# A change to a kernel

A Trainium2 kernel in raw Bass. Each change is traced through the code before it is run; then its result is given, and at the end why.

## The inputs

The reference program's inputs, by name, type and shape:

~~~text
x: float32 [1, 256, 256]
ctx_1024: float32 [1, 4096, 256]
fside_BxSxS2_0: float32 [1, 256, 4096]
mask_BxSxS2_ik1: int32 [1, 256, 4096]
mask_Bx1xS2_bf1: bool [1, 1, 4096]
L0_xattn_wq_k: float32 [256, 256]
L0_xattn_wq_b: float32 [256]
L0_xattn_wk_k: float32 [256, 256]
L0_xattn_wk_b: float32 [256]
L0_xattn_wv_k: float32 [256, 256]
L0_xattn_wv_b: float32 [256]
L0_xattn_wo_k: float32 [256, 256]
L0_xattn_wo_b: float32 [256]
L0_attn_Wq: float32 [256, 256]
L0_attn_Wk: float32 [256, 256]
L0_attn_Wv: float32 [256, 256]
L0_attn_Wo: float32 [256, 256]
L0_ffn_router_w: float32 [256, 8]
L0_ffn_router_b: float32 [8]
L0_ffn_expert_w: float32 [8, 256, 256]
L0_ffn_expert_b: float32 [8, 256]
L1_xattn_wq_kernel: float32 [256, 256]
L1_xattn_wq_bias: float32 [256]
L1_xattn_wk_kernel: float32 [256, 256]
L1_xattn_wk_bias: float32 [256]
L1_xattn_wv_kernel: float32 [256, 256]
L1_xattn_wv_bias: float32 [256]
L1_xattn_wo_kernel: float32 [256, 256]
L1_xattn_wo_bias: float32 [256]
L1_attn_g: float32 [1, 1, 256]
L1_attn_b: float32 [1, 1, 256]
L1_attn_w_qkv: float32 [256, 3072]
L1_attn_w_out: float32 [1024, 256]
L1_attn_b_out: float32 [256]
L1_ffn_Wg: float32 [8, 256]
L1_ffn_W1: float32 [8, 512, 256]
L1_ffn_W2: float32 [8, 256, 512]
L1_ffn_W3: float32 [8, 512, 256]
L2_xattn_Wk: float32 [256, 256]
L2_xattn_bk: float32 [256]
L2_xattn_Wv: float32 [256, 256]
L2_xattn_bv: float32 [256]
L2_xattn_Wq: float32 [256, 256]
L2_xattn_bq: float32 [256]
L2_xattn_Wo: float32 [256, 256]
L2_xattn_bo: float32 [256]
L2_attn_W1: float32 [256, 256]
L2_attn_b1: float32 [256]
L2_attn_W2: float32 [256, 256]
L2_attn_b2: float32 [256]
L2_attn_W3: float32 [256, 256]
L2_attn_b3: float32 [256]
L2_attn_W4: float32 [256, 256]
L2_attn_b4: float32 [256]
L2_ffn_Wg: float32 [8, 256, 256]
L2_ffn_Wu: float32 [8, 256, 256]
L2_ffn_Wd: float32 [8, 256, 256]
L2_ffn_Wr: float32 [256, 8]
L2_ffn_temperature: float32 [1]
L3_xattn_Wq: float32 [256, 256]
L3_xattn_bq: float32 [256]
L3_xattn_Wk: float32 [256, 256]
L3_xattn_bk: float32 [256]
L3_xattn_Wv: float32 [256, 256]
L3_xattn_bv: float32 [256]
L3_xattn_Wo: float32 [256, 256]
L3_xattn_bo: float32 [256]
L3_attn_gamma: float32 [256]
L3_attn_beta: float32 [256]
L3_attn_Wg: float32 [256, 256]
L3_attn_bg: float32 [256]
L3_attn_Wc: float32 [256, 256]
L3_attn_bc: float32 [256]
L3_ffn_w1: float32 [256, 1024]
L3_ffn_b1: float32 [1024]
L3_ffn_w2: float32 [1024, 256]
L3_ffn_b2: float32 [256]
~~~

## The kernel

This version passes the check below. Parts that the changes do not touch are left out, as marked.

~~~python
import math
from contextlib import ExitStack
import concourse.bass as bass
from concourse import mybir
F32 = mybir.dt.float32
BF16 = mybir.dt.bfloat16
I32 = mybir.dt.int32
U32 = mybir.dt.uint32
U8 = mybir.dt.uint8
ALU = mybir.AluOpType
ACT = mybir.ActivationFunctionType
AX = mybir.AxisListType
P = 128
D = 256
NT = 256
QT = NT // P
CT = D // P
KEYS = 4096
KT = KEYS // P
H = 16
HD = D // H
LAYERS = 4
CHUNK = 512
NCHUNK = KEYS // CHUNK
GROUP = 4
NGROUP = KT // GROUP
UNROLL = 4
Q_SCALE = float(HD) ** -0.5
KEYED = 2
SHIELDED = 1
NORM_FILL, FOLD_FILL, TOP_FILL = 16, 6, 28
SOFTMAX_FILL, SCAN_FILL = 12, 12
NEG = -(2.0 ** 100)
E = 8
EPS = 1e-5
PARTS_BESIDE = [3, 2, 2]
PAIRS = [(k, q) for k, n in enumerate(PARTS_BESIDE) for q in range(n)]
R_MAX = 96
R_MASK = R_MAX + 3
ROW_AT = [HD * i for i in range(6)] + [R_MASK + 1]
R_ALL = R_MASK + 1 + HD
K_DONE = 16 * len(PAIRS)
# ... lines 43 to 48 stand in the diff
class Sems:
    def __init__(self, nc, ctx, prefix):
        self.nc, self.prefix, self.made = nc, prefix, {}
        ctx.callback(self.clear)
    def clear(self):
        for sem in self.made.values():
            self.nc.sync.sem_clear(sem)
            self.nc.release_semaphore(sem)
    def __call__(self, name):
        if name not in self.made:
            self.made[name] = self.nc.alloc_semaphore(f"{self.prefix}_{name}")
        return self.made[name]
class Chain:
    def __init__(self, eng, sem):
        self.eng, self.sem, self.n = eng, sem, 0
    def __call__(self, ins):
        self.n += 1
        ins.then_inc(self.sem, 1)
        self.eng.wait_ge(self.sem, self.n)
def wait_apart(eng, sem, value, least):
    value = value if isinstance(value, int) else eng.to_reg(value)
    eng.wait_ge(sem, least)
    eng.wait_ge(sem, value)
class Count:
    def __init__(self):
        self.n = 0
    def next(self):
        self.n += 1
        return self.n - 1
class Core:
    pass
class Stage:
    def __init__(self, S):
        self.S = S
        self.on_sync = self.on_tensor = self.on_scalar = self.on_vector = self.on_gpsimd = lambda eng: None
    def sync(self, f):
        self.on_sync = f
    def tensor(self, f):
        self.on_tensor = f
    def scalar(self, f):
        self.on_scalar = f
    def vector(self, f):
        self.on_vector = f
    def gpsimd(self, f):
        self.on_gpsimd = f
def run_in_turn(nc, first, second, third):
    with nc.Block() as block:
        @block.sync
        def _(sp):
            first.on_sync(sp)
            second.on_sync(sp)
            third.on_sync(sp)
        @block.tensor
        def _(pe):
            first.on_tensor(pe)
            second.on_tensor(pe)
            third.on_tensor(pe)
        @block.scalar
        def _(act):
            first.on_scalar(act)
            second.on_scalar(act)
            third.on_scalar(act)
        @block.vector
        def _(dve):
            first.on_vector(dve)
            second.on_vector(dve)
            third.on_vector(dve)
        @block.gpsimd
        def _(pool):
            first.on_gpsimd(pool)
            second.on_gpsimd(pool)
            third.on_gpsimd(pool)
def norm_dve(c, dve, S, src, dst, n=0):
    for t in range(QT):
        dve.bn_stats(c.stats[:, t, :], src[:, t, :]).then_inc(S("norm_stats"), 1)
    dve.wait_ge(S("norm_stats"), QT * (n + 1))
    for t in range(QT):
        dve.bn_aggr(c.moments[:, t, :], c.stats[:, t, :]).then_inc(S("norm_moments"), 1)
    dve.wait_ge(S("norm_moments"), QT * (n + 1))
    dve.tensor_scalar(c.var[:, :], c.moments[:, :, 1], EPS, None, ALU.add).then_inc(S("norm_var"), 1)
# ... lines 129 to 132 left out
def norm_pool(c, pool, S, n=0):
# ... lines 134 to 136 left out
    for ct in range(CT):
        for t in range(QT):
            ins = pe.transpose(c.ps[:, bank, ct * NT + t * P:ct * NT + (t + 1) * P],
                               src[:, t, ct * P:(ct + 1) * P], c.ident[:, :])
    ins.then_inc(S(name), 1)
def keep_warm(c, pe, n, bank=7):
    for _ in range(n):
        pe.matmul(c.ps[:, bank, :], c.identb[:, :], c.idle[:, :], start=True, stop=True)
def by_tokens_pe(c, pe, out, srcT, w, bias, n_ct=CT):
    for t in range(QT):
        if bias is not None:
            pe.matmul(out[t], c.ones[0:1, 0:P], bias, start=True, stop=False)
        for ct in range(n_ct):
            ins = pe.matmul(out[t], srcT[:, ct, t * P:(t + 1) * P], w[:, ct, :],
                            start=(ct == 0 and bias is None), stop=(ct == n_ct - 1))
    return ins
def add_stream_dve(c, dve, S, bank):
    dve.tensor_tensor(c.x[:, :, :], c.ps[:, bank, :].rearrange("p (t d) -> p t d", t=QT), c.x[:, :, :],
                      ALU.add).then_inc(S("x_added"), 1)
    dve.wait_ge(S("x_added"), 1)
class Operands:
    def __init__(self, c, ctx):
        self.c = c
        self.kop = ctx.enter_context(c.nc.sbuf_tensor("kop", [P, UNROLL, KEYS], BF16))
        self.vraw = ctx.enter_context(c.nc.sbuf_tensor("vraw", [P, UNROLL, KT * HD], F32))
        self.S = Sems(c.nc, ctx, "ops")
    def load_piece(self, eng, l, h, piece):
        u = h % UNROLL
        if piece < len(PAIRS):
            at = ROW_AT[piece]
            eng.dma_start(self.kop[at:at + HD, u, :], self.c.kparts[l, PAIRS[piece][0], HD * h:HD * (h + 1), :])\
               .then_inc(self.S(f"k_loaded{u}"), 16)
        if piece == len(PAIRS):
            eng.dma_start(self.vraw[:, u, :].rearrange("p (n x) -> p n x", n=V_UNITS),
                          self.c.vals[l, :, :].rearrange("p (n h x) -> p n h x", n=V_UNITS, h=H)[:, :, h, :])\
               .then_inc(self.S(f"v_loaded{u}"), 16)
    def load(self, eng, l, h):
        for piece in range(len(PAIRS) + 1):
            self.load_piece(eng, l, h, piece)
    def load_first(self, eng, l):
        for h in range(UNROLL):
            self.load(eng, l, h)
    def load_q(self, eng, sem, heads, pieces):
        for rows, at in pieces:
            eng.dma_start(self.c.qop[at:at + rows.stop - rows.start, heads, :], self.c.qparts[rows, heads, :])\
               .then_inc(sem, 16)
class QueryParts:
    def __init__(self, c, l, rest, qp):
        self.c, self.l, self.rest, self.qp = c, l, rest, qp
    def half(self, tile, mt):
        return tile[:, mt * NT:(mt + 1) * NT]
    def project(self, pe, S, banks):
        c = self.c
        for mt in range(CT):
            for ct in range(CT):
                ins = pe.matmul(c.ps[:, banks[mt], 0:NT], c.wq[:, ct, mt * P:(mt + 1) * P], c.xT[:, ct, :],
                                start=(ct == 0), stop=(ct == CT - 1))
            ins.then_inc(S("q_psum"), 1)
    def first_and_second(self, act, S, banks):
        c = self.c
        for mt in range(CT):
            act.wait_ge(S("q_psum"), mt + 1)
            act.activation(self.half(self.qp[:, 0, :], mt), c.ps[:, banks[mt], 0:NT], ACT.Identity,
                           bias=c.bq[:, self.l, mt:mt + 1]).then_inc(S("q_part0"), 1)
        for mt in range(CT):
            act.wait_ge(S("q_rested"), mt + 1)
            act.activation(self.half(self.qp[:, 1, :], mt), self.half(self.rest, mt), ACT.Copy).then_inc(S("q_part1"), 1)
    def rest_and_third(self, dve, S, banks):
        c = self.c
        for mt in range(CT):
            dve.wait_ge(S("q_part0"), mt + 1)
            dve.scalar_tensor_tensor(out=self.half(self.rest, mt), in0=c.ps[:, banks[mt], 0:NT],
                                     scalar=c.bq[:, self.l, mt:mt + 1], in1=self.half(self.qp[:, 0, :], mt),
                                     op0=ALU.add, op1=ALU.subtract).then_inc(S("q_rested"), 1)
        for mt in range(CT):
            dve.wait_ge(S("q_part1"), mt + 1)
            dve.tensor_tensor(self.half(self.qp[:, 2, :], mt), self.half(self.rest, mt), self.half(self.qp[:, 1, :], mt),
                              ALU.subtract).then_inc(S("q_part2"), 1)
    def store(self, sp, S):
        for part in range(3):
# ... lines 217 to 222 stand in the diff
        self.c.ops.load_q(eng, self.c.ops.S("q_first"), slice(0, UNROLL), Q_BESIDE[2 * half:2 * half + 2])
    def load_rest(self, sp):
        self.c.ops.load_q(sp, self.c.ops.S("q_rest"), slice(UNROLL, H), Q_BESIDE)
def project_context(c):
    nc = c.nc
    NK = CT * NCHUNK
    NV, VSLOTS = V_UNITS, 2
    VB = KT // NV
    PIECE = CHUNK
    PIECES = 2 * QT * KEYS // LAYERS // PIECE
    FIND_AT = 5
    SLOTS, RESTS = 5, 2
    EARLY = 4
    K_BANKS, V_BANKS = (0, 1, 4, 5), (2, 3, 6, 7)
    X_BANK, Q_BANKS = 2, (3, 6)
    units = [(l, n) for l in range(LAYERS) for n in range(NK)]
    units_by = lambda slot, u: 16 * len([i for i in range(u) if i % VSLOTS == slot])
    stored_by = lambda slot, u: 16 * len([i for i in range(u) if i % SLOTS == slot])
    with ExitStack() as ctx:
        S = Sems(nc, ctx, "kv")
        sb = lambda name, shape, dt: ctx.enter_context(nc.sbuf_tensor(name, shape, dt))
        vst = sb("vst", [P, VSLOTS, H, VB, HD], F32)
        ctxT = sb("ctxT", [P, CT, KEYS], F32)
        wk = sb("wk", [P, CT, D], F32)
        wv = sb("wv", [P, CT, D], F32)
        bk = sb("bk", [P, LAYERS, CT], F32)
        bv = sb("bv", [P, 2, D], F32)
        kp = sb("kp", [P, SLOTS, 3, CHUNK], BF16)
        rest = sb("rest", [P, RESTS, CHUNK], F32)
        raw = sb("raw", [P, 2, PIECE], I32)
        q = QueryParts(c, 0, c.gT[:, KT - 2:KT, :].rearrange("p k q -> p (k q)"),
                       c.neg_k[:, KT - 6:KT, :].rearrange("p (s t) q -> p s (t q)", s=3))
        block = ctx.enter_context(nc.Block())
        ctx_v = c.a["ctxT"].rearrange("(t p) k -> p t k", p=P)
        vout = c.vals.rearrange("l p (n h k e) -> l p n h k e", n=NV, h=H, k=VB)
        key_pieces = [m for b in (1, 0) for m in range(KT // 2) if m // 2 % 2 == b]
        def mask_piece(l, i):
            raw_i, n = raw[:, i % 2, :], PIECES * l + i
            if n < 2 * PIECES:
                t, at = n % QT, PIECE * (n // QT)
                cols = slice(at, at + PIECE)
                return c.a["mask"][t * P:(t + 1) * P, cols], raw_i, c.neg_q[:, t, cols]
            first = PIECE // NT * key_pieces[n - 2 * PIECES]
            tiles_k = slice(first, first + PIECE // NT)
            return (c.a["maskT"].rearrange("(k p) q -> p k q", p=P)[:, tiles_k, :],
                    raw_i.rearrange("p (k q) -> p k q", q=NT), c.neg_k[:, tiles_k, :])
        def factor_groups(l):
            return [g for b in (1, 0) for g in range(NGROUP) if g % 2 == b][2 * l:2 * l + 2]
        blind = c.xn[:, 0, :]
        best_seen = c.xn[:, 1, 0:QT * 4].rearrange("p (t i) -> p t i", t=QT)
        most_seen, blind_q = c.xn[:, 1, 16:16 + QT], c.xn[:, 1, 32:32 + QT]
        kept = c.att[:, :, :]
        @block.sync
        def _(sp):
            def load_ctx(j):
                sp.dma_start(ctxT[:, :, j * CHUNK:(j + 1) * CHUNK], ctx_v[:, :, j * CHUNK:(j + 1) * CHUNK])\
                  .then_inc(S(f"ctx_loaded{j}"), 16)
            load_ctx(0)
            sp.dma_start(c.x[:, :, :], c.a["x"].rearrange("(t p) d -> p t d", p=P)).then_inc(S("x_loaded"), 16)
            sp.dma_start(c.bq[:, :, :], c.a["bq4"]).then_inc(S("bias_loaded"), 16)
            sp.dma_start(c.wq[:, :, :], c.a["wq4"][0, :, :].rearrange("(t p) n -> p t n", p=P)).then_inc(S("wq_loaded"), 16)
            for j in range(1, NCHUNK):
                load_ctx(j)
            for l in range(LAYERS):
                for n in range(NK):
                    u = NK * l + n
                    sp.wait_ge(S("k_split"), u + 1)
                    sp.dma_start(c.kparts[l, :, (n // NCHUNK) * P:(n // NCHUNK + 1) * P,
                                          (n % NCHUNK) * CHUNK:(n % NCHUNK + 1) * CHUNK]
                                 .rearrange("s p k -> p s k"), kp[:, u % SLOTS, :, :]).then_inc(S(f"k_stored{u % SLOTS}"), 16)
                    if l == 2 and n == NK - 2:
                        sp.wait_ge(S("blind_found"), 1)
                        for t in range(QT):
                            sp.dma_start(c.blind_row[t * P:(t + 1) * P, :], blind_q[:, t:t + 1]).then_inc(S("blind_stored"), 16)
                    if u == EARLY:
                        q.store(sp, S)
                    if u == 2 * EARLY:
                        q.load_half(sp, S, 0)
                        q.load_half(sp, S, 1)
                        q.load_rest(sp)
                    if l >= 2:
                        for i in range(2):
                            c.ops.load_piece(sp, 0, 2 * (l - 2) + n // (NK // 2), 2 * (n % (NK // 2)) + i)
                for n in range(NV):
                    b = NV * l + n
                    sp.wait_ge(S("v_staged"), KT * l + VB * (n + 1))
                    sp.dma_start(vout[l, :, n, :, :, :], vst[:, b % VSLOTS, :, :, :])\
                      .then_inc(c.ops.S(f"v_stored{b % VSLOTS}"), 16)
# ... lines 311 to 313 left out
                if l == 1:
                    for slot in range(SLOTS):
                        sp.wait_ge(S(f"k_stored{slot}"), stored_by(slot, NK))
                    for slot in range(VSLOTS):
                        sp.wait_ge(c.ops.S(f"v_stored{slot}"), units_by(slot, NV))
                    sp.wait_ge(S("kop_ones"), UNROLL)
# ... lines 320 to 413 left out
        def _(dve):
            dve.memset(c.qop[96:P, :, :], 0.0).then_inc(S("qop_set"), 1)
# ... lines 416 to 449 left out
            for l in range(LAYERS):
# ... lines 451 to 465 left out
                for k in range(KT):
                    v, b = KT * l + k, NV * l + k // VB
                    dve.wait_ge(S("v_psum"), v + 1)
                    if k % VB == 0 and b >= VSLOTS:
                        dve.wait_ge(c.ops.S(f"v_stored{b % VSLOTS}"), 16 * (b // VSLOTS))
                    dve.tensor_tensor(vst[:, b % VSLOTS, :, k % VB, :],
                                      c.ps[:, V_BANKS[v % 4], 0:D].rearrange("p (h e) -> p h e", h=H),
                                      bv[:, l % 2, :].rearrange("p (h e) -> p h e", h=H), ALU.add).then_inc(S("v_staged"), 1)
        @block.gpsimd
        def _(pool):
            pool.memset(c.minus_half[:, :], -0.5).then_inc(S("half_filled"), 1)
            for tile in (c.ident, c.identb):
                pool.memset(tile[:, :], 0.0).then_inc(S("filled"), 1)
            pool.wait_ge(S("filled"), 2)
            for tile in (c.ident, c.identb):
                pool.affine_select(out=tile[:, :], in_=tile[:, :], compare_op=ALU.not_equal, fill=1.0, base=0,
                                   pattern=[[-1, P]], channel_multiplier=1).then_inc(S("placed"), 1)
            pool.wait_ge(S("half_filled"), 1)
            norm_pool(c, pool, S)
            pool.wait_ge(S("wq_loaded"), 16)
            pool.tensor_scalar(c.wq[:, :, :], c.wq[:, :, :], Q_SCALE, None, ALU.mult).then_inc(S("wq_scaled"), 1)
            def third(u):
                pool.wait_ge(S("k_second"), u + 1)
                pool.tensor_tensor(kp[:, u % SLOTS, 2, :], rest[:, u % RESTS, :], kp[:, u % SLOTS, 1, :], ALU.subtract)\
                    .then_inc(S("k_split"), 1)
            for l in range(LAYERS):
                for n in range(NK):
                    third(NK * l + n)
                if l == 0:
                    fill_constants(c, pool, S)
                for i in range(PIECES):
                    pool.wait_ge(S(f"mask_loaded{i % 2}"), 16 * (PIECES // 2 * l + i // 2 + 1))
                    _, src, dst = mask_piece(l, i)
                    pool.tensor_scalar(dst, src, -1.0, -NEG, ALU.add, ALU.mult).then_inc(S("mask_made"), 1)
                    pool.wait_ge(S("mask_made"), PIECES * l + i + 1)
                    if l < 2 and i % 4 == 1:
                        u = 2 * l + i // 4
                        pool.memset(c.ops.kop[96:P, u, :], 1.0).then_inc(S("kop_ones"), 1)
                        pool.wait_ge(S("kop_ones"), u + 1)
def fill_constants(c, pool, S):
    for tile, value in ((c.idle, 1.0), (c.fold, 0.0), (c.ones, 1.0), (c.tri, 0.5), (c.den16, 0.0)):
        pool.memset(tile[:, :], value).then_inc(S("later_filled"), 1)
    pool.wait_ge(S("later_filled"), 5)
    for g in range(4):
        pool.affine_select(out=c.fold[:, :], in_=c.fold[:, :], compare_op=ALU.not_equal, fill=1.0,
                           base=-32 * g, pattern=[[-1, 32]], channel_multiplier=1).then_inc(S("later_placed"), 1)
        pool.wait_ge(S("later_placed"), g + 1)
    for at in (0, 2 * P):
        pool.affine_select(out=c.tri[:, at:at + P], in_=c.tri[:, at:at + P], compare_op=ALU.is_ge, fill=0.0,
                           base=0, pattern=[[1, P]], channel_multiplier=-1).then_inc(S("later_placed"), 1)
    pool.memset(c.den16[:, HD:HD + 1], 1.0).then_inc(S("later_placed"), 1)
    pool.iota(c.count8_i[:, :], pattern=[[1, E]], base=0, channel_multiplier=0).then_inc(S("later_placed"), 1)
    pool.wait_ge(S("later_placed"), 8)
    pool.tensor_copy(c.count8[:, :], c.count8_i[:, :]).then_inc(S("later_placed"), 1)
    pool.wait_ge(S("later_placed"), 9)
def queries(c, l, ctx):
    S = Sems(c.nc, ctx, f"q{l}")
    sb = lambda name, shape, dt: ctx.enter_context(c.nc.sbuf_tensor(f"{name}_q{l}", shape, dt))
    q = QueryParts(c, l, sb("qrest", [P, CT * NT], F32), sb("qp", [P, 3, CT * NT], BF16))
    warm = sb("warm", [P, 1], F32)
    banks = (1, 2)
    blind = sb("blind", [P, NT], BF16) if l == SHIELDED else None
    stage = Stage(S)
    stage.blind = blind
    @stage.vector
    def _(dve):
        norm_dve(c, dve, S, c.x, c.xn)
        dve.memset(c.qop[96:P, :, :], 0.0).then_inc(S("qop_set"), 1)
        q.rest_and_third(dve, S, banks)
        if l == SHIELDED:
            dve.wait_ge(S("masks_summed"), 1)
            dve.tensor_scalar(blind[:, :], c.ps[:, 7, 0:NT], (KEYS - 0.5) * NEG, None, ALU.is_le).then_inc(S("blind_found"), 1)
    @stage.gpsimd
    def _(pool):
        norm_pool(c, pool, S)
    @stage.tensor
    def _(pe):
        if l == SHIELDED:
            for k in range(KT):
                ins = pe.matmul(c.ps[:, 7, 0:NT], c.idle[:, 0:P], c.neg_k[:, k, :], start=(k == 0), stop=(k == KT - 1))
            ins.then_inc(S("masks_summed"), 1)
        else:
            keep_warm(c, pe, NORM_FILL)
        pe.wait_ge(S("norm_done"), QT)
        turn_pe(c, pe, S, c.xn, 0, "x_turned")
        pe.wait_ge(S("xT_ready"), 1)
        q.project(pe, S, banks)
    @stage.scalar
    def _(act):
        act.activation(warm[:, :], c.ones[:, 0:1], ACT.Exp).then_inc(S("table"), 1)
        act.wait_ge(S("x_turned"), 1)
# ... lines 557 to 572 stand in the diff
    SC = QT * NCHUNK
    LAG = 2 if weighted else 4
    NP = 2 * LAG
    AHEAD = 32 if weighted else 24
    FIRST = AHEAD // 2
    ORDER = WEIGHTED_ORDER if weighted else MASKED_ORDER if by_query else PLAIN_ORDER
    SUM_AT, TURN_AT = (1, 1) if weighted else (2, 5) if by_query else (3, 5)
    SHIELD = (2, 5, 7) if l == SHIELDED else ()
    SHARED = (0, 2, 4, 6) if weighted else ()
    RING = 3
    ops, kop, qop, vraw = c.ops, c.ops.kop, c.qop, c.ops.vraw
    S = Sems(nc, ctx, f"att{l}")
    sb = lambda name, shape, dt: ctx.enter_context(nc.sbuf_tensor(f"{name}_a{l}", shape, dt))
    vop = sb("vop", [P, 2, KT, 32], F32)
    prob = sb("prob", [P, NP, GROUP * NT], F32)
    used = sb("used", [P, NP, GROUP * NT], F32) if weighted else prob
    best = sb("best", [P, 2, SC], F32)
    nmax = sb("nmax", [P, 2, QT], F32)
    mrest = sb("mrest", [P, 2, QT], F32)
    mpart = sb("mpart", [P, 2, QT, R_MASK], BF16)
    acc = sb("acc", [P, 2, NT], F32)
    rden = sb("rden", [P, 2, QT], F32)
    dump = sb("dump", [P, 1, CHUNK] if weighted else [P, 2, 2 * CHUNK], BF16) if by_query else None
    if weighted:
        below = sb("below", [P, 2, CHUNK], F32)
        part = sb("part", [P, 4, QT, NGROUP // 2], F32)
        scale = sb("scale", [P, 4, QT, NGROUP // 2], F32)
        product = sb("product", [P, QT, NGROUP // 2], F32)
        pairs = sb("pairs", [P, QT, NGROUP // 4], F32)
        others = sb("others", [P, 2, QT], F32)
        den = sb("den", [P, 2, QT], F32)
    warm = sb("warm", [P, 1], F32)
    stage = Stage(S)
    pair = lambda b: c.ps[:, b:b + 2, :].rearrange("p b n -> p (b n)")
    first_banks = [pair(0), pair(3), pair(5)]
    last_first = [max(n for n in range(FIRST) if n % 3 == r) for r in range(3)]
    st_order = sorted((1, 2), key=lambda r: last_first[r])
    st_bank = lambda n: first_banks[st_order[n % 2]]
    sums_out = c.ps[:, 7, 0:NT]
    turn_out = c.ps[:, 7, NT:2 * NT]
    own = [g for g in range(NGROUP) if weighted and g not in SHARED]
    summed = lambda h, t, j: FIRST + SC // 2 * (h - 2) + len(own) * t + own.index(j) + 1
    shields = lambda n: len(SHIELD) * (n // NGROUP) + SHIELD.index(n % NGROUP)
    @stage.sync
    def _(sp):
        sp.dma_start(c.bo[:, :], c.a["bo4"][l:l + 1, :].to_broadcast((P, D))).then_inc(S("bias"), 16)
        sp.dma_start(c.wo[:, :, :], c.a["wo4"][l, :, :].rearrange("(t p) n -> p t n", p=P)).then_inc(S("wo"), 16)
        if l + 1 < LAYERS:
            if asked is not None:
                sp.wait_ge(asked.S("q_psum"), CT)
            sp.dma_start(c.wq[:, :, :], c.a["wq4"][l + 1, :, :].rearrange("(t p) n -> p t n", p=P))\
              .then_inc(S("wq"), 16)
        if l == 0:
            for slot in range(2):
                sp.wait_ge(ops.S(f"v_stored{slot}"), 16 * V_UNITS * LAYERS // 2)
        for h in range(H - UNROLL):
            sp.wait_ge(S("st_psum"), NGROUP * (h + 1))
            sp.wait_ge(S("v_filled"), h + 1)
            ops.load(sp, l, h + UNROLL)
        if load_next is not None:
            load_next(sp)
        if l == KEYED:
            sp.wait_ge(asked.S("mask_placed"), 16)
    @stage.tensor
    def _(pe):
# ... lines 638 to 644 stand in the diff
                pe.wait_ge(S("s_read"), i - RING + 1)
            elif i < 2:
                pe.wait_ge(S("first_read"), last_first[0] + 1)
            return c.ps[:, i % RING, :]
        def by_queries(out, at):
            h, chunk = at // SC, at % SC
            t, j = chunk // NCHUNK, chunk % NCHUNK
            return pe.matmul(out, qop[0:R_ALL, h, t * P:(t + 1) * P],
                             kop[0:R_ALL, h % UNROLL, j * CHUNK:(j + 1) * CHUNK], start=True, stop=True)
        def by_keys(h, g):
            n = NGROUP * h + g
            if n < 2:
                pe.wait_ge(S("first_read"), last_first[st_order[n]] + 1)
            elif (n - 2) % NGROUP in SHIELD:
                pe.wait_ge(S("bounded"), shields(n - 2) + 1)
            else:
                pe.wait_ge(S("exp_done"), n - 1)
            if g == 0:
                pe.wait_ge(S("max_set"), h + 1)
            for j in range(GROUP):
                k = g * GROUP + j
                added = by_query and g not in SHIELD and g not in own
                ins = pe.matmul(st_bank(n)[:, j * NT:(j + 1) * NT], kop[0:R_ALL, h % UNROLL, k * P:(k + 1) * P],
                                qop[0:R_ALL, h, :], start=(j % 2 == 0), stop=(not added and j % 2 == 1))
                if added and j % 2 == 1:
                    ins = pe.matmul(st_bank(n)[:, (j - 1) * NT:(j + 1) * NT], c.identb[:, :],
                                    c.neg_k[:, k - 1:k + 1, :], start=False, stop=True)
            ins.then_inc(S("st_psum"), 1)
        def sums(n):
            g = n % NGROUP
            pe.wait_ge(S("exp_done"), n + 1)
            for j in range(GROUP):
                pe.matmul(sums_out[32 * j:32 * j + 32, :], c.den16[:, :], prob[:, n % NP, j * NT:(j + 1) * NT],
                          start=(g == 0), stop=False, skip_group_check=True)
        def values(n):
            h, g = n // NGROUP, n % NGROUP
            if g in SHARED:
                pe.wait_ge(S("weighted_pool"), len(SHARED) * h + SHARED.index(g) + 1)
            elif weighted:
                pe.wait_ge(S("weighted"), len(own) * h + own.index(g) + 1)
            elif g in SHIELD:
                pe.wait_ge(S("shielded"), shields(n) + 1)
            else:
                pe.wait_ge(S("exp_done"), n + 1)
            for j in range(GROUP):
                ins = pe.matmul(sums_out[32 * j:32 * j + 32, :], vop[:, h % 2, g * GROUP + j, :],
                                used[:, n % NP, j * NT:(j + 1) * NT], start=(g == 0 and not weighted),
                                stop=(g == NGROUP - 1), skip_group_check=True)
            ins.then_inc(S("pv_psum"), 1)
        def two_values(first):
            for n in (first, first + 1):
                if n % NGROUP == 0:
                    h = n // NGROUP
                    pe.wait_ge(S("v_filled"), h + 1)
                    if h + 1 < H:
                        pe.wait_ge(S("max_set"), h + 2)
                    if h > 0:
                        pe.wait_ge(S("sums_read"), h)
                if weighted and n % NGROUP not in own:
                    sums(n)
            for n in (first, first + 1):
                values(n)
        def turn_max(h):
            pe.wait_ge(S("max_split"), h + 1)
            if h > 1:
                pe.wait_ge(S("sums_read"), h - 1)
            for t in range(QT):
                ins = pe.matmul(turn_out[0:R_MASK, t * P:(t + 1) * P], mpart[:, h % 2, t, :], c.identb[:, :],
                                start=True, stop=True)
            ins.then_inc(S("max_turned"), 1)
        def fold(h):
            bank = ring_bank()
            pe.wait_ge(S("sums_read"), h + 1)
            for t in range(QT):
                ins = pe.matmul(bank[:, t * 32:(t + 1) * 32], acc[:, h % 2, t * P:(t + 1) * P], c.fold[:, :],
                                start=True, stop=True)
            ins.then_inc(S("s_psum"), 1)
        for n in range(FIRST):
            if 2 * n % SC == 0:
                loaded(2 * n // SC)
# ... lines 725 to 731 left out
        for h in range(H):
            at, g, n = SC * h + AHEAD, 0, NGROUP * h - LAG
            for step in ORDER:
                if step == "C":
                    if at < SC * H:
                        if at % SC == 0:
                            loaded(at // SC)
                        by_queries(ring_bank(), at).then_inc(S("s_psum"), 1)
                    at += 1
# ... lines 741 to 747 left out
                elif step == "T" and h + 1 < H:
# ... lines 749 to 751 left out
        for n in range(NGROUP * H - LAG, NGROUP * H, 2):
            two_values(n)
        fold(H - 1)
# ... lines 755 to 757 left out
    def _(act):
        def place_max(h):
            act.wait_ge(S("max_turned"), h + 1)
            act.activation(qop[R_MAX:R_MASK, h, :], turn_out[R_MAX:R_MASK, :], ACT.Copy).then_inc(S("max_set"), 1)
# ... lines 762 to 764 left out
        if asked is None:
            act.activation(warm[:, :], c.ones[:, 0:1], ACT.Exp).then_inc(S("table"), 1)
        def sum_part(h, t, j, lowered, at):
            if h >= 4 and t == 0 and j == own[0]:
                act.wait_ge(S("gathered"), h - 3)
            act.activation(lowered, lowered, ACT.Exp, scale=-1.0, bias=best[:, h % 2, at:at + 1],
                           accum_out=part[:, h % 4, t, own.index(j):own.index(j) + 1]).then_inc(S("summed"), 1)
# ... lines 772 to 788 left out
        for h in range(H):
            at, g = SC * h + AHEAD, 0
            for step in ORDER:
                if step == "C":
                    last = at - 1
# ... lines 794 to 797 left out
                    if at < SC * H:
                        slot_of[at] = slots.next()
                    at += 1
# ... lines 801 to 816 left out
                if g == SUM_AT and weighted and h + 1 < H:
                    find_scale(h + 1)
                if g == TURN_AT and h + 1 < H:
                    place_max(h + 1)
                g += 1
        read_sums(H - 1)
    @stage.vector
    def _(dve):
# ... lines 825 to 849 left out
        def normalise(h):
# ... lines 851 to 853 left out
            if weighted:
                dve.wait_ge(S("gathered"), h + 1)
                dve.tensor_tensor(den[:, h % 2, :], folded[:, :, HD], others[:, h % 2, :], ALU.add).then_inc(S("den_added"), 1)
                dve.wait_ge(S("den_added"), h + 1)
            dve.reciprocal(rden[:, h % 2, :], den[:, h % 2, :] if weighted else folded[:, :, HD]).then_inc(S("den_inverted"), 1)
            dve.wait_ge(S("den_inverted"), h + 1)
            dve.tensor_tensor(c.att[:, :, HD * h:HD * (h + 1)], folded[:, :, 0:HD],
                              rden[:, h % 2, :].unsqueeze(2).to_broadcast((P, QT, HD)), ALU.mult)\
# ... lines 862 to 877 left out
        for h in range(H):
            at = SC * h + AHEAD
            for step in ORDER:
                if step == "C":
                    if at < SC * H:
                        k = slots.next()
                        chunk = at % SC
# ... lines 885 to 888 left out
                        if weighted and chunk == 0:
                            dve.wait_ge(S("scaled"), QT * (at // SC - 1))
                        if chunk % NCHUNK in own:
                            lowered = below[:, at // 2 % 2, :]
                            if at >= AHEAD + 4:
                                dve.wait_ge(S("summed"), summed(at // SC, chunk // NCHUNK, chunk % NCHUNK) - 2)
                        chunk_max(best[:, at // SC % 2, chunk:chunk + 1], c.ps[:, k % RING, :], chunk // NCHUNK,
                                  chunk % NCHUNK, CHUNK, k, S("s_read"), lowered)
                        if chunk == SC - 1:
                            dve.wait_ge(S("s_read"), k + 1)
                            row_max(at // SC)
                    at += 1
# ... lines 901 to 906 left out
        if weighted:
            weigh(NGROUP * (H - 1) + own[-1])
        normalise(H - 1)
    @stage.gpsimd
    def _(pool):
        step = Chain(pool, S("max_step"))
        def split(h):
# ... lines 914 to 916 left out
            part = lambda i: mpart[:, h % 2, :, R_MAX + i]
            step(pool.tensor_copy(part(0), nmax[:, h % 2, :]))
            step(pool.tensor_tensor(mrest[:, h % 2, :], nmax[:, h % 2, :], part(0), ALU.subtract))
            step(pool.tensor_copy(part(1), mrest[:, h % 2, :]))
            pool.tensor_tensor(part(2), mrest[:, h % 2, :], part(1), ALU.subtract).then_inc(S("max_split"), 1)
        def fill(h):
            u = h % UNROLL
            pool.wait_ge(ops.S(f"v_loaded{u}"), 16 * (H // UNROLL * l + h // UNROLL + 1))
            if h > 1:
                pool.wait_ge(S("pv_psum"), NGROUP * (h - 1))
            pool.tensor_copy(vop[:, h % 2, :, 0:HD], vraw[:, u, :].rearrange("p (k e) -> p k e", e=HD))\
# ... lines 928 to 939 left out
        def gather(h):
# ... lines 941 to 943 left out
            gather_step(pool.tensor_tensor(product[:, :, :], part[:, h % 4, :, :], scale[:, h % 4, :, :], ALU.mult))
# ... lines 945 to 947 left out
        def find_seen(i, g):
            pool.tensor_scalar(seen(g), seen(g), 0.0, None, ALU.is_equal).then_inc(S("seen_found"), 1)
            pool.wait_ge(S("seen_found"), 2 * i + 1)
            pool.tensor_tensor(seen(g), seen(g), asked.blind[:, :].unsqueeze(1).to_broadcast((P, GROUP, NT)), ALU.add)\
# ... lines 952 to 960 left out
        pool.memset(vop[:, :, :, HD:32], 0.0).then_inc(S("cleared"), 1)
        pool.wait_ge(S("cleared"), 2)
        pool.memset(vop[:, :, :, HD:HD + 1], 0.0 if weighted else 1.0).then_inc(S("cleared"), 1)
        pool.wait_ge(S("cleared"), 3)
        fill(0)
        if l == SHIELDED:
            pool.wait_ge(asked.S("blind_found"), 1)
# ... lines 968 to 972 left out
        if asked is not None:
            pool.wait_ge(asked.S("norm_done"), QT)
# ... lines 975 to 980 left out
        for h in range(H):
            for g in SHIELD[:1]:
                shield(h, g)
            if h + 1 < H:
# ... lines 985 to 987 left out
            for i, g in enumerate(SHARED):
                weigh(h, g)
                if i == 0 and 0 < h < H - 1:
# ... lines 991 to 993 left out
            if not SHARED and 0 < h < H - 1:
# ... lines 995 to 999 left out
    S = Sems(c.nc, ctx, f"o{l}")
# ... lines 1001 to 1020 left out
def turn_act(c, act, S, bank=0, n=0):
# ... lines 1022 to 1037 left out
        self.S = Sems(c.nc, ctx, "taylor_w")
# ... lines 1039 to 1046 left out
def taylor(c, weights):
    nc = c.nc
    G = H // 4
    with ExitStack() as ctx:
        S = Sems(nc, ctx, "taylor")
# ... lines 1052 to 1055 left out
        vop = sb("vop", [P, QT, H, 32], F32)
# ... lines 1057 to 1062 left out
        def _(sp):
            c.ops.load_first(sp, 1)
        @block.gpsimd
        def _(pool):
            norm_pool(c, pool, S)
            pool.memset(vop[:, :, :, HD:32], 0.0).then_inc(S("vop_zero"), 1)
            pool.wait_ge(S("vop_zero"), 1)
            pool.memset(vop[:, :, :, HD:HD + 1], 1.0).then_inc(S("vop_ones"), 1)
        @block.tensor
        def _(pe):
# ... lines 1073 to 1086 left out
            def scores(g):
                for j in range(4):
# ... lines 1089 to 1091 left out
                    rows = slice(32 * j, 32 * j + HD)
# ... lines 1093 to 1132 left out
        def _(act):
# ... lines 1134 to 1137 left out
            act.activation(vop[:, :, :, 0:HD].rearrange("p t h e -> p (t h) e"),
                           c.ps[:, 5, :].rearrange("p (n e) -> p n e", e=HD), ACT.Copy).then_inc(S("v_ready"), 1)
# ... lines 1140 to 1152 left out
        def _(dve):
# ... lines 1154 to 1157 left out
            def normalise(g):
                dve.wait_ge(S("turned_back"), g + 1)
                folded = c.ps[:, 5, 0:QT * P].rearrange("p (t j e) -> p t j e", t=QT, j=4)
                link(dve.tensor_scalar(den[:, :, :], folded[:, :, :, HD], 1e-12, None, ALU.add))
                link(dve.reciprocal(den[:, :, :], den[:, :, :]))
                dve.tensor_tensor(c.att[:, :, 64 * g:64 * g + 64].rearrange("p t (j e) -> p t j e", j=4),
                                  folded[:, :, :, 0:HD], den[:, :, :].unsqueeze(3).to_broadcast((P, QT, 4, HD)),
# ... lines 1165 to 1182 left out
        self.S = Sems(c.nc, ctx, "first_w")
# ... lines 1184 to 1199 left out
        S = Sems(nc, ctx, "first")
# ... lines 1201 to 1296 left out
def turn_scaled_act(c, act, S, scales, gb, bank=0):
# ... lines 1298 to 1311 left out
        self.S = Sems(c.nc, ctx, "frames_w")
# ... lines 1313 to 1323 left out
def frames(c, weights, load_next):
# ... lines 1325 to 1329 left out
    with ExitStack() as ctx:
        S = Sems(nc, ctx, "frames")
# ... lines 1332 to 1355 left out
        def _(sp):
# ... lines 1357 to 1359 left out
            c.ops.load_first(sp, KEYED)
            sp.wait_ge(S("neg_made"), 1)
            sp.dma_start(c.ops.kop[R_MASK:R_MASK + 1, :, :],
                         neg_row[0:1, :].unsqueeze(1).to_broadcast((1, UNROLL, KEYS))).then_inc(S("mask_placed"), 16)
            sp.wait_ge(S("mask_placed"), 16)
# ... lines 1365 to 1608 left out
class ChosenExperts:
# ... lines 1610 to 1612 left out
        self.S = Sems(c.nc, ctx, "choose")
# ... lines 1614 to 1616 left out
    def load_group(self, sp, n, w, g, name):
        src = self.c.a[f"e_w{n}"].rearrange("e (t p) n -> p (e t) n", p=P)
        half = src.shape[1] // 2
        sp.dma_start(w[:, E // 2 * g:E // 2 * (g + 1), :, :].rearrange("p e t n -> p (e t) n"),
                     src[:, g * half:(g + 1) * half, :]).then_inc(self.S(f"{name}{g}"), 16)
# ... lines 1622 to 1625 left out
def experts_choose(c, weights):
    nc = c.nc
    w1, S = weights.w1, weights.S
    HIDDEN = weights.HIDDEN
    HT = HIDDEN // P
    PLACES = NT // E
# ... lines 1632 to 1635 left out
    with ExitStack() as ctx:
# ... lines 1637 to 1653 left out
        place = sb("place", [P, PLACES], F32)
# ... lines 1655 to 1671 left out
        def _(pool):
# ... lines 1673 to 1677 left out
            pool.tensor_scalar(place[:, :], place_f[:, :], 0.5, None, ALU.mult).then_inc(S("place"), 1)
            pool.wait_ge(S("place"), 1)
# ... lines 1680 to 1769 left out
        def _(dve):
# ... lines 1771 to 1793 left out
            dve.wait_ge(S("place"), 1)
            link(dve.tensor_tensor(here[:, :, :, :], by_place(two(1)),
                                   place[:, :].unsqueeze(1).unsqueeze(1).to_broadcast((P, QT, E, PLACES)), ALU.is_equal))
# ... lines 1797 to 1811 left out
        self.S = Sems(c.nc, ctx, "plain_w")
# ... lines 1813 to 1824 left out
def plain_attention(c, weights):
    nc = c.nc
    SCALE = D ** -0.5
    with ExitStack() as ctx:
        S = Sems(nc, ctx, "plain")
# ... lines 1830 to 1843 left out
        def _(sp):
            c.ops.load_first(sp, 3)
# ... lines 1846 to 1930 left out
        self.S = Sems(c.nc, ctx, "zone_w")
# ... lines 1932 to 1947 left out
        S = Sems(nc, ctx, "zone")
# ... lines 1949 to 2031 left out
        self.S = Sems(c.nc, ctx, "last_w")
# ... lines 2033 to 2041 left out
        a, S = self.c.a, self.S
# ... lines 2043 to 2053 left out
        S = Sems(nc, ctx, "gru")
# ... lines 2055 to 2136 left out
        S = Sems(nc, ctx, "ffn")
# ... lines 2138 to 2179 left out
def program(nc, a, out, steps=None):
    ctx = ExitStack()
    with ctx:
# ... lines 2183 to 2209 left out
        c.qparts = nc.dram_tensor("qparts", (3 * HD, H, NT), BF16).ap()
        c.blind_row = nc.dram_tensor("blind_row", (NT, 1), F32).ap()
        c.vals = nc.dram_tensor("vals", (LAYERS, P, KT * D), F32).ap()
        c.ops = Operands(c, ctx)
        steps = 12 if steps is None else steps
        with ExitStack() as early:
            c.gT = early.enter_context(nc.sbuf_tensor("gT", [P, KT, NT], F32))
            for_frames = FrameWeights(c, early)
            with ExitStack() as masks:
# ... lines 2219 to 2221 left out
                with nc.sbuf_tensor("qop0", [P, H, NT], BF16) as c.qop:
# ... lines 2223 to 2249 left out
        store(c, out)
def cross(c, l, by_query, weighted, load_next=None):
    with ExitStack() as ctx:
        asked = None
        if l > 0:
            c.qop = ctx.enter_context(c.nc.sbuf_tensor(f"qop{l}", [P, H, NT], BF16))
            asked = queries(c, l, ctx)
        attended = attend(c, l, by_query, weighted, ctx, asked, load_next)
        added = project_out(c, l, ctx, attended)
        run_in_turn(c.nc, asked or Stage(None), attended, added)
def store(c, out):
    nc = c.nc
    with ExitStack() as ctx:
        S = Sems(nc, ctx, "end")
        block = ctx.enter_context(nc.Block())
        @block.sync
        def _(sp):
            sp.dma_start(out.rearrange("(t p) d -> p t d", p=P), c.x[:, :, :]).then_inc(S("stored"), 16)
            sp.wait_ge(S("stored"), 16)
# ... lines 2269 to 2280 left out
def lay_out(inputs, np):
# ... lines 2282 to 2290 left out
    turned_heads = lambda a: np.ascontiguousarray(a.reshape(*a.shape[:-1], H, HD).swapaxes(-1, -2).reshape(a.shape))
# ... lines 2292 to 2300 left out
    for w in "qk":
        spaced = np.zeros((D, H, 32), np.float32)
        spaced[:, :, :HD] = i[f"L0_attn_W{w}"].T.reshape(D, H, HD)
        out[f"t_w{w}"] = spaced.reshape(D, H * 32)
# ... lines 2305 to 2332 left out
~~~

## The check

Each version is built for the chip and then run in the instruction-level simulator with its race detector on. The run must end, and the outputs must be finite and agree with the reference within bounds. A version can fail by a data race, a semaphore race, a deadlock, NaN or inf, wrong values, a read of memory that it has not written, or a refusal by the build. The simulator fills memory that was never written with NaN and refuses most reads of bytes that still belong to an earlier tile. The race detector takes semaphore waits and drains, with what follows from them, as order. Queue order serves between TensorE's matmuls and transposes, except in the row-tile case below; on another engine it does not order a compute instruction's write after an earlier compute instruction's read, whatever the distance. It also counts as data races, when nothing orders them, two engines on one PSUM bank and 32-partition quadrant, reads included; two matmuls from different row tiles of one tiling mode into one bank and quadrant; and two Pool instructions in which different Q7 cores both read or both write the same 16 partitions, the cores being counted from each operand's start partition. A wait on an engine's compute instruction covers its earlier compute instructions. Most reads of SBUF or PSUM bytes last written under another tensor's name are refused, padding included.

## Change 1, to the kernel above

~~~diff
--- before.py
+++ after.py
@@ -43,6 +43,8 @@
 V_UNITS = 4
 Q_BESIDE = [(slice(0, 48), 0), (slice(0, 32), 48), (slice(0, 16), 80), (slice(16, 32), R_MASK + 1)]
 Q_DONE = 16 * len(Q_BESIDE)
+Q_PLACES = [(0, 48, 80), (16, 64, R_MASK + 1), (32,)]
+Q_PLACED = 16 * CT * 7
 WEIGHTED_ORDER = "WK CCK C V C T C WK CCK C V F C WKK CCC V C KK W CCC V".replace(" ", "")
 MASKED_ORDER = "CCK CCK CCK CVV CCK KCCKF CKCT KCCC VV".replace(" ", "")
 PLAIN_ORDER = "CCKCKCCV CCKCKCV CKCCT KF CKCCKC VV".replace(" ", "")
@@ -217,6 +219,14 @@
             sp.wait_ge(S(f"q_part{part}"), CT)
             sp.dma_start(self.c.qparts.rearrange("(s t e) h q -> s (e h) t q", s=3, t=CT)[part, :, :, :],
                          self.qp[:, part, :].rearrange("p (t q) -> p t q", t=CT)).then_inc(S("q_stored"), 16)
+    def place(self, eng, S, part):
+        eng.wait_ge(S("qop_set"), 1)
+        for t in range(CT):
+            eng.wait_ge(S(f"q_part{part}"), t + 1)
+            for at in Q_PLACES[part]:
+                eng.dma_start(self.c.qop[at + HD // CT * t:at + HD // CT * (t + 1), :, :],
+                              self.half(self.qp[:, part, :], t).rearrange("(e h) q -> e h q", h=H))\
+                   .then_inc(self.c.ops.S("q_first"), 16)
     def load_half(self, eng, S, half):
         eng.wait_ge(S("qop_set"), 1)
         eng.wait_ge(S("q_stored"), 48)
@@ -557,16 +567,15 @@
         act.activation(c.xT[:, :, :], c.ps[:, 0, :].rearrange("p (t n) -> p t n", t=CT), ACT.Copy)\
            .then_inc(S("xT_ready"), 1)
         q.first_and_second(act, S, banks)
-        q.load_half(act, S, 1)
+        q.place(act, S, 1)
     @stage.sync
     def _(sp):
         if l == KEYED:
             sp.wait_ge(S("qop_set"), 1)
             sp.dma_start(c.qop[R_MASK:R_MASK + 1, :, :], c.ops.kop[R_MAX:R_MAX + 1, 0, :]
                          .rearrange("o (h q) -> o h q", h=H)).then_inc(S("mask_placed"), 16)
-        q.store(sp, S)
-        q.load_half(sp, S, 0)
-        q.load_rest(sp)
+        q.place(sp, S, 0)
+        q.place(sp, S, 2)
     return stage
 def attend(c, l, by_query, weighted, ctx, asked, load_next):
     nc = c.nc
@@ -638,7 +647,9 @@
         slots = Count()
         def loaded(h):
             pe.wait_ge(ops.S(f"k_loaded{h % UNROLL}"), K_DONE * (H // UNROLL * l + h // UNROLL + 1))
-            pe.wait_ge(ops.S("q_first" if h < UNROLL else "q_rest"), Q_DONE * (l + 1))
+            pe.wait_ge(ops.S("q_first"), Q_DONE + Q_PLACED * l)
+            if l == 0 and h >= UNROLL:
+                pe.wait_ge(ops.S("q_rest"), Q_DONE)
         def ring_bank():
             i = slots.next()
             if i >= RING:
~~~

### Trace

1. The hunks, in order.
 - Constants: `Q_PLACES` and `Q_PLACED = 16 * CT * 7` = 224 are new.
 - `QueryParts.place` is new. It issues DMAs from SBUF `qp` straight into SBUF `qop`, each raising `q_first` by 16.
 - `queries`, ScalarE: `load_half(act, S, 1)` becomes `place(act, S, 1)`.
 - `queries`, sync: `store`, `load_half(…, 0)` and `load_rest` become `place` of parts 0 and 2.
 - `attend.loaded`: `q_first` is awaited at `Q_DONE + Q_PLACED * l`, and `q_rest` only for `l == 0 and h >= UNROLL`.

2. Do the destination rows match the old ones?
 - `Q_BESIDE` puts qparts rows 0-47 at 0, which means part 0 at 0, part 1 at 16 and part 2 at 32.
 - It puts rows 0-31 at 48, which means part 0 at 48 and part 1 at 64.
 - Rows 0-15 go to 80 (part 0), and rows 16-31 to `R_MASK + 1` = 100 (part 1).
 - `Q_PLACES` lists part 0 at 0, 48, 80, part 1 at 16, 64, 100 and part 2 at 32. The seven blocks agree.

3. Does each element land on the right row and head?
 - `store` used `"(s t e) h q -> s (e h) t q"`, so partition p = 16e + h of half t belongs to row 8t + e, head h.
 - `place` writes `qop[at + 8t : at + 8(t+1), :, :]` from `"(e h) q -> e h q"` with h = 16.
 - First trip (part 0, t=0, at=0): partition 0 goes to row 0 head 0, partition 17 to row 1 head 1.
 - Last trip (part 2, t=1, at=32): partition 127 goes to row 47, head 15. Both sides have shape [8, 16, 256], bf16. The mapping is the old one.

4. Is the count right? Part 0 has 3 places, part 1 has 3 and part 2 has 1, which is 7 per half and 14 DMAs over two halves: 14 * 16 = 224 per layer.
 - Layer 0 still runs `load_half` twice with two pieces each, giving 64 = `Q_DONE`, plus `load_rest`, giving `q_rest` 64.
 - Targets are 64, 288, 512 and 736 for layers 0 to 3, each the full total at that point, so no partial sum from different DMAs can meet the wait. Increments of the next layer start after the `Block` of the previous `cross` has ended.

5. Are heads 4 to 15 covered now that `q_rest` is not awaited for l > 0? Each `place` DMA writes all 16 heads, and `loaded(0)` waits for the full count, so every head is in before the first `by_queries`. For l = 0, h = 4, both waits stand.

6. Source ordering. On ScalarE, `place(act, S, 1)` waits `q_part1` at 1, then 2, raised by its own earlier ACTIVATEs; those need `q_rested` from VectorE, which needs `q_part0`. No cycle. On sync, part 0 waits `q_part0` and part 2 waits `q_part2`, raised after `q_part1`. None of these waits depends on sync, so nothing stalls. `qp` is allocated in the `cross` context and written once, so no later write within this `cross` meets these reads.

7. Destination ordering. The only overlap with another writer is rows 100-115 against `dve.memset(c.qop[96:P, :, :], 0.0)`. `place` opens with `eng.wait_ge(S("qop_set"), 1)` on both issuing engines. The mask row is 99 and `place_max` writes 96-98, outside every placed block. The fourteen blocks are disjoint, and together they fill rows 0-95 and 100-115, all that `qop[0:R_ALL]` needs beside 96-99.

8. Waits that leave with the removed blocks: `q_part0..2 >= CT` on sync, and `q_stored >= 48` on sync and ScalarE. Did ScalarE lean on the latter?
 - `place_max` needs the memset, and `qop_set` is still awaited on ScalarE.
 - PSUM banks 1 and 2 are read by VectorE in `rest_and_third`; ScalarE has passed `q_rested >= 2` before `q_part1`, so those reads are over.
 - TensorE rewrites banks 1 and 2 only after `q_first` is full, which follows part 1 and part 2.
 - The sync load into `c.wq` keeps its own `asked.S("q_psum")` wait. At `l == SHIELDED` the blind test on bank 7 was never ordered by `q_stored`; its consumer keeps `blind_found`.

9. Is the new source pattern legal? `"(e h) q -> e h q"` on an SBUF tensor has dim 0 stepping 16 partitions (count 8) and dim 1 stepping one partition (count 16).
 - The Trainium skill's DMA page warns that an SBUF-side pattern whose non-leading dim steps whole partitions builds and runs but mis-addresses, since the partition comes from dim 0 only. Taken as written, h = 1 would read one `qp` row (1536 elements) further along the same partition, in other tensors' bytes.
 - The page's example, `(k p) f -> p k f`, swaps the order and cannot be merged. Here 16 rows x 8 and 1 row x 16 are adjacent, in order, and equal one run of 128 partitions; the destination likewise merges to 8 partitions of 4096. Two sides with different splits are an ordinary DMA reshape.
 - The printed lines do not show whether the dims are merged or emitted as written. If merged, or read flat, the values are those of step 3. If taken literally, the read fails on foreign bytes. This stays open as the one real risk.

10. Sizes: runs of 256 bf16 are 512 B, and 128 runs per DMA are far below 65,535 descriptors. There is no dtype cast, so issue from SP and ACT is allowed. No tile is added.

11. Weighing. Counts, rows, waits and PSUM orders all close. The riskiest access is the partition-splitting source of `place`; its order closes with `eng.wait_ge(S(f"q_part{part}"), t + 1)`, and its addressing closes only if the two partition dims act as the one contiguous run they form. That reading is the likelier, so a pass is forecast, with a foreign or out-of-bounds read as the main alternative.

Verdict before the run: it passes the check (chance of passing: 62 in 100).

### Result

The version was refused by the build.

~~~text
AssertionError: Cannot rearrange SBTensorHandle or PSumTensorHandle across different partitions
  line 98, in run_in_turn: @block.sync
  line 100, in _: first.on_sync(sp)
  line 577, in _: q.place(sp, S, 0)
  line 228, in place: self.half(self.qp[:, part, :], t).rearrange("(e h) q -> e h q", h=H))\
~~~

## Trying a fix

Step 9 left this open: the refused `rearrange("(e h) q -> e h q", h=H)` in `place`, reached from `q.place(sp, S, 0)`, splits 128 partitions into two dims, so the pattern is neither merged nor read flat. A repair must keep the partitions in dim 0; one way is one copy per head, of the 8 partitions 16e + h.

~~~diff
--- before.py
+++ after.py
@@ -45,5 +45,5 @@
 Q_DONE = 16 * len(Q_BESIDE)
 Q_PLACES = [(0, 48, 80), (16, 64, R_MASK + 1), (32,)]
-Q_PLACED = 16 * CT * 7
+Q_PLACED = 16 * CT * 7 * H
 WEIGHTED_ORDER = "WK CCK C V C T C WK CCK C V F C WKK CCC V C KK W CCC V".replace(" ", "")
 MASKED_ORDER = "CCK CCK CCK CVV CCK KCCKF CKCT KCCC VV".replace(" ", "")
@@ -225,7 +225,8 @@
             eng.wait_ge(S(f"q_part{part}"), t + 1)
             for at in Q_PLACES[part]:
-                eng.dma_start(self.c.qop[at + HD // CT * t:at + HD // CT * (t + 1), :, :],
-                              self.half(self.qp[:, part, :], t).rearrange("(e h) q -> e h q", h=H))\
-                   .then_inc(self.c.ops.S("q_first"), 16)
+                for h in range(H):
+                    eng.dma_start(self.c.qop[at + HD // CT * t:at + HD // CT * (t + 1), h, :],
+                                  self.half(self.qp[h:P:H, part, :], t))\
+                       .then_inc(self.c.ops.S("q_first"), 16)
     def load_half(self, eng, S, half):
         eng.wait_ge(S("qop_set"), 1)
~~~

Both sides become [8, 256] with partitions in dim 0 alone, and partition 16e + h still reaches row 8t + e of head h. Each layer now issues 224 copies, so it adds 3584 and the last target is 64 + 3 * 3584 = 10816. The waits before the copies are unchanged. The risks are a refusal of a partition slice with step 16 and a limit on the semaphore's value; neither is shown by a printed line, and a pass is likelier. Chance of passing: 72 in 100.

The patched version failed with a data race.

~~~text
RaceCondition: Single-core race (core 0)
READ(qop2) without proper synchronization with prior op WRITE(qop2) that updates q2_mask_placed to 16, but this READ only waited on q2_mask_placed >= 0 since its last clear or decrement (17 increments before that are not counted). The prior op is SDMA packets on HWDGE queue of SP (qSPDynamicHW) engines 0,1,2,3,4,5,6,7,8,9,10,11,12,13,14,15 (#557 on engine 0).
Prior Instruction I-13351 :  SP DMACopy wait:S[q2_qop_set]>=1 out=[dt.bfloat16@qop2_set+405504:[[4096, 1], [256, 16], [1, 256]]] in=[dt.bfloat16@kop_set+1572864:[[16384, 1], [256, 16], [1, 256]]] queue=qSPDynamicHW mode=Copy oob_is_err=True cce_op=AluOpType.bypass single_packet=False ant_dge_precooked=False  update:S[q2_mask_placed]+=16
[cut]
~~~

### A second try, on top of the first

The refusal by the build is gone, and a fault that it hid now shows. Instruction I-13351 is the copy into `c.qop[R_MASK:R_MASK + 1, :, :]` at `l == KEYED`: 405504 is 99 * 4096. It raises `mask_placed` by 16 on engines 0 to 15, and the message says that the read of `qop2` waited on it for 0. The reader's own line is cut; it is likely TensorE, whose matmuls read `qop[0:R_ALL]`. `loaded` awaits only `q_first`. Before the change, later copies of 48 and 32 rows on the sync queue could vouch for row 99 on all 16 engines; the copies of `place` have 8 partitions each, likely on 8 engines, and nothing is ordered across engines. The wait on `mask_placed` at the end of `attend` is on sync alone. TensorE needs that wait in `loaded`, before its first read.

~~~diff
--- before.py
+++ after.py
@@ -650,4 +650,6 @@
             pe.wait_ge(ops.S(f"k_loaded{h % UNROLL}"), K_DONE * (H // UNROLL * l + h // UNROLL + 1))
             pe.wait_ge(ops.S("q_first"), Q_DONE + Q_PLACED * l)
+            if l == KEYED:
+                pe.wait_ge(asked.S("mask_placed"), 16)
             if l == 0 and h >= UNROLL:
                 pe.wait_ge(ops.S("q_rest"), Q_DONE)
~~~

`loaded(0)` runs before the first matmul that reads `qop`, so row 99 has landed by then; repeated waits at 16 are already met. The mask copy waits only on `qop_set`, which VectorE raises without TensorE's queries, so no cycle arises. The run has got past layer 1, so the stepped slice and the first counts hold. What remains is layer 3, whose target is 10816, and any other order that the old stores lent; a pass is likely. Chance of passing: 85 in 100.

The patched version passed the check.

The run confirms that the stepped slice builds, the target of 10816 is met and the wait on `mask_placed` removes the race; the patched version was not run on a chip. It cures both faults, at the price of 224 copies a layer instead of 14. Try two says that "`loaded` awaits only `q_first`"; it also awaits `k_loaded`, but before the first reads of `qop` that count covers only copies issued before the mask copy, and says nothing of row 99.

## Why change 1 failed

In raw Bass, an SBUF tile's dim 0 is its partition, and a rearrange must not split it. The rule comes from the build's message, and it agrees with the Trainium skill's DMA page: the partition comes from dim 0 alone. Before the change, `store` kept `qp` at 128 partitions and let the DRAM side carry the split into e and h.

The second fault has its own rule. A DMA has landed for a reader when its own full count is awaited, or when increments that are ordered after its writes on every DMA engine it uses are awaited. A strongly ordered increment vouches for earlier writes of its own DMA engine alone. In this kernel the copies of `place`, spread over fewer engines than the mask row's copy, cannot vouch for the rest of it. The reader's own wait on `mask_placed` does not depend on how other copies are spread.

On a chip. The build refuses this version, so no program exists and nothing reaches a chip.

The trace in hindsight. Step 9 reached the right operand and the right rule, then leaned on an assumption. It said that the two partition dims "equal one run of 128 partitions", and step 11 called that reading the likelier, though nothing printed merges them. It also weighed only mis-addressing, never a refusal while building.

Step 7 placed the mask row outside every placed block, and step 8 listed the departing waits. Neither asked which wait orders the reads of row `R_MASK` at `l == KEYED`, so step 11 was wrong to say that the waits "all close". The printed `sp.wait_ge(asked.S("mask_placed"), 16)` is a wait of the sync engine, late in its part of `attend`. The first try's run showed the race, and the patched version adds the wait on TensorE.

To carry over. When a change moves a DMA's reshape from a DRAM side to an SBUF tile, check that no rearrange splits dim 0, the partition. When it replaces copies whose counts a reader awaits, check which other writes those counts also vouched for, and give each such write that no remaining wait covers a wait of its own.
